# A change to a kernel

A Trainium2 kernel in Tile for eight cores. Each change is traced through the code before it is run; then its result is given, and at the end why.

## The reference

~~~python
import numpy as np
import jax
import jax.numpy as jnp
def _softmax(x, axis=-1):
    return jax.nn.softmax(x, axis=axis)
def _gelu(x):
    return jax.nn.gelu(x, approximate=True)
def _silu(x):
    return jax.nn.silu(x)
def _sigmoid(x):
    return jax.nn.sigmoid(x)
def _layernorm(x, axis=-1, eps=1e-05):
    m = jnp.mean(x, axis=axis, keepdims=True)
    v = jnp.var(x, axis=axis, keepdims=True)
    return (x - m) / jnp.sqrt(v + eps)
def _scatter_add(tgt, idx, src, axis=0):
    return tgt.at[idx].add(src)
def _segment_sum(src, seg, n):
    return jax.ops.segment_sum(src, seg, n)
kernel_name = 'mk_rec_standalone_d1_rec_r8_cf7125'
def setup_float32(seed: int=0):
    np.random.seed(seed)
    _w = jnp.asarray
    def _rec_inputs():
        import jax
        import jax.numpy as jnp
        _rk = jax.random.key(0)
        r_x = -0.000292821 + 1.00034 * jax.random.normal(jax.random.fold_in(_rk, 1), (2048, 32, 64), jnp.float32)
        return r_x
    r_x = _rec_inputs()
    def _L0_rec_setup():
        import itertools
        import jax, jax.numpy as jnp
        import numpy as np
        N_DIM = 32
        EMB = 64
        PAIRS = np.array(list(itertools.combinations(range(N_DIM), 2)))
        IDX_I = jnp.asarray(PAIRS[:, 0])
        IDX_J = jnp.asarray(PAIRS[:, 1])
        key = jax.random.key(0)
        k1, k2 = jax.random.split(key)
        x = jax.random.normal(k1, (256, N_DIM, EMB), dtype=jnp.float32)
        W = jax.random.normal(k2, (len(PAIRS), EMB, EMB), dtype=jnp.float32) * (1.0 / np.sqrt(EMB))
        return {'x': x, 'W': W}
    _L0_rec_all = _L0_rec_setup()
    _L0_rec_in = {k: v for k, v in _L0_rec_all.items() if k in ('W',)}
    del _L0_rec_all
    return {'r_x': r_x, 'L0_rec_W': _L0_rec_in['W']}
def reference_float32(r_x, L0_rec_W):
    import jax
    import jax.numpy as jnp
    def _L0_rec_ref(x, W):
        import itertools
        import jax, jax.numpy as jnp
        import numpy as np
        N_DIM = 32
        EMB = 64
        PAIRS = np.array(list(itertools.combinations(range(N_DIM), 2)))
        IDX_I = jnp.asarray(PAIRS[:, 0])
        IDX_J = jnp.asarray(PAIRS[:, 1])
        xi = x[:, IDX_I]
        xj = x[:, IDX_J]
        out = jnp.einsum('bpe,pfe->bpf', xi, W) * xj
        return out
    y = _L0_rec_ref(r_x, L0_rec_W)
    return y
_drawn_inputs = setup_float32
def setup_float32(seed=0):
    import zlib
    import numpy as np
    out = dict(_drawn_inputs(seed))
    spreads = {}
    factors = {}
    for name, (base, spread) in spreads.items():
        noise = np.random.default_rng([zlib.crc32(name.encode()), seed]).standard_normal(out[name].shape)
        drawn = base * np.exp(spread * noise) if base else spread * noise
        out[name] = jnp.asarray(drawn.astype(out[name].dtype))
    for name, factor in factors.items():
        out[name] = (out[name] * factor).astype(out[name].dtype)
    return out
def setup_inputs():
    return {k: jnp.asarray(v).astype(jnp.bfloat16) for k, v in setup_float32(0).items()}
def reference(**inputs):
    out = reference_float32(**{k: v.astype(jnp.float32) for k, v in inputs.items()})
    return jax.tree.map(lambda v: v.astype(jnp.bfloat16), out)
~~~

## The kernel

This version passes the check below.

~~~python
from concourse import bass, mybir
from concourse.libnrt import (
    PhysicalAddress,
    get_dma_mask_from_physical,
    logical_to_physical_core_id,
)
from concourse.masks import make_identity
BF = mybir.dt.bfloat16
F32 = mybir.dt.float32
GROUPS = [list(range(8))]
ND, EMB, NPAIR = 32, 64, 496
PAIRS = [(i, j) for i in range(ND) for j in range(i + 1, ND)]
WAVES = (range(1, 2), range(2, 4), range(4, 8))
WAVE_OF = {r: q for q, rs in enumerate(WAVES) for r in rs}
def input_shard_spec():
    return {"r_x": (("core_a", "core_b", "hbm"), None, None)}
def _segments(p0, n):
    segs = []
    k = 0
    while k < n:
        i, j = PAIRS[p0 + k]
        m = 1
        while k + m < n and PAIRS[p0 + k + m][0] == i:
            m += 1
        segs.append((k, m, i, j))
        k += m
    return segs
def kernel(tc, ins, outs):
    nc = tc.nc
    ET = mybir.EngineType
    x, w = ins["r_x"], ins["L0_rec_W"]
    out = outs[0]
    NG = NPAIR // 16
    wv = w.rearrange("(s p) f e -> s (p f) e", p=8)
    outv = out.rearrange("(t b) p f -> t b (p f)", b=128)
    BATCHES = [(0, 1), (1, 1)] + [(g, min(4, NG - g)) for g in range(2, NG, 4)]
    batch_of = {g: (b, g - g0) for b, (g0, n) in enumerate(BATCHES) for g in range(g0, g0 + n)}
    ROUNDS = [(0, 1, 0), (1, 1, 0), (0, 2, 1)]
    for g in range(2, NG, 2):
        ROUNDS += [(g, min(2, NG - g), 0), (g, min(2, NG - g), 1)]
    ship = {2: 2}
    for b in range(3, len(BATCHES)):
        ship[ROUNDS.index((BATCHES[b - 1][0], 2, 1))] = b
    with (
        tc.sbuf_pool(name="const", bufs=1) as const,
        tc.sbuf_pool(name="wload", bufs=2) as wload,
        tc.sbuf_pool(name="prodp", bufs=4) as prodp,
        tc.sbuf_pool(name="recvp", bufs=3) as recvp,
        tc.psum_pool(name="pst", bufs=2) as pst,
        tc.psum_pool(name="psm", bufs=6) as psm,
        tc.manual_schedule(engines={ET.PE, ET.SP, ET.Activation, ET.DVE}),
    ):
        stage = {}
        def stage_tile(b):
            if b < 2:
                stage[b] = const.tile([128, 2, 4, EMB], BF, name=f"wn{b}")
            else:
                stage[b] = wload.tile([128, 8, 4, EMB], BF, name="wn")
            return stage[b]
        def fetch_w(b, engine, **kw):
            g0, n = BATCHES[b]
            engine.dma_start(
                out=stage[b][:, 0 : 2 * n],
                in_=wv[2 * g0 : 2 * g0 + 2 * n].rearrange("s (q a) e -> q s a e", a=4),
                **kw,
            )
        tiny = const.tile([128, 8], F32, name="tiny")
        nc.vector.memset(tiny[:], 0.0)
        warm = const.tile([128, 512], BF, name="warm")
        nc.vector.memset(warm[:].bitcast(F32), 0.0)
        nc.scalar.copy(tiny[:, 4:8], tiny[:, 0:4])
        ident = const.tile([128, 128], BF, name="ident")
        make_identity(nc, ident[:])
        xn = [const.tile([128, ND, EMB], BF, name=f"xn{t}") for t in range(2)]
        stage_tile(0)
        stage_tile(1)
        fetch_w(0, nc.sync)
        nc.sync.dma_start(out=xn[0][:, 0:17, :], in_=x[0:128, 0:17, :])
        nc.sync.dma_start(out=xn[0][:, 17:ND, :], in_=x[0:128, 17:ND, :])
        fetch_w(1, nc.sync)
        nc.sync.dma_start(out=xn[1][:], in_=x[128:256, :, :])
        is_root = nc.sync.partition_id() == 0
        not_root = nc.scalar.partition_id() != 0
        for b in (2, 3):
            stage_tile(b)
            nc.vector.memset(stage[b][:].rearrange("p s a e -> p (s a e)").bitcast(F32), 0.0)
        fetch_w(2, nc.scalar, cond=not_root)
        for _ in range(3):
            ps = psm.tile([128, 512], F32, name="ps_m")
            nc.tensor.matmul(ps[:], warm[:, 0:128], warm[:], start=True, stop=True)
        xT = [const.tile([128, ND, 128], BF, name=f"xT{t}") for t in range(2)]
        have_xT = set()
        def need_xT(t, i):
            if (t, i) in have_xT:
                return
            have_xT.add((t, i))
            ps = pst.tile([128, 128], BF, name="ps_t")
            for h in range(2):
                nc.tensor.transpose(
                    ps[64 * h : 64 * h + 64, :], xn[t][:, i, :], ident[:]
                )
            if i < 2:
                nc.vector.tensor_copy(xT[t][:, i, :], ps[:])
            else:
                nc.scalar.copy(xT[t][:, i, :], ps[:])
        wT = [
            const.tile([128, n, 512], BF, name=f"wT{b}") for b, (_, n) in enumerate(BATCHES)
        ]
        def make_wT(b):
            for k in range(BATCHES[b][1]):
                ps = pst.tile([128, 4, 128], BF, name="ps_t")
                for a in range(4):
                    for h in range(2):
                        nc.tensor.transpose(
                            ps[64 * h : 64 * h + 64, a, :],
                            stage[b][:, 2 * k + h, a, :],
                            ident[:],
                        )
                nc.scalar.copy(wT[b][:, k, :].rearrange("p (q a) -> p a q", a=4), ps[:])
        def compute(t, g0, ng, prod):
            for g in range(g0, g0 + ng):
                b, gk = batch_of[g]
                for h in range(2):
                    p0 = g * 16 + h * 8
                    for i in sorted({PAIRS[p0 + k][0] for k in range(8)}):
                        need_xT(t, i)
                    ps = psm.tile([128, 512], F32, name="ps_m")
                    sl = slice(64 * h, 64 * h + 64)
                    for k, m, i, j in _segments(p0, 8):
                        nc.tensor.matmul(
                            ps[:, k * 64 : (k + m) * 64],
                            xT[t][sl, i, :],
                            wT[b][sl, gk, k * 64 : (k + m) * 64],
                            start=True,
                            stop=True,
                        )
                    for k, m, i, j in _segments(p0, 8):
                        o = (g - g0) * 1024 + h * 512 + k * 64
                        nc.vector.tensor_tensor(
                            out=prod[:, o : o + m * 64],
                            in0=ps[:, k * 64 : (k + m) * 64],
                            in1=xn[t][:, j : j + m, :].rearrange("b j f -> b (j f)"),
                            op=mybir.AluOpType.mult,
                        )
        live = {}
        def exchange(rnd):
            g0, ng, t = ROUNDS[rnd]
            n = ng * 1024
            prod = prodp.tile([128, 2048], BF, name="prod")
            recv = recvp.tile([128, 7, 2048], BF, name="recv")
            live[rnd] = (prod, recv)
            compute(t, g0, ng, prod)
            wb = ship.get(rnd)
            if wb is not None:
                make_wT(wb)
                if wb + 1 < len(BATCHES):
                    if wb + 1 not in stage:
                        stage_tile(wb + 1)
                    fetch_w(wb + 1, nc.scalar, cond=not_root)
            shared = [recv[:]] + ([wT[wb][:]] if wb is not None else [])
            with tc.collective(
                replica_groups=GROUPS,
                shared_outs=shared,
                sems=4 if wb is not None else 3,
                stream=f"s{rnd % 3}",
                alternate_barrier_sems=True,
            ) as cc:
                for arm in tc.SwitchCoreId([ET.Pool], n=256):
                    rank = arm.logical % 8
                    base = arm.logical - rank
                    phys = [
                        logical_to_physical_core_id(
                            base + r, arm.node_id_4, trn_type="TRN2"
                        )
                        for r in range(8)
                    ]
                    masks = [get_dma_mask_from_physical(p, phys[0]) for p in phys]
                    if rank == 0:
                        cc.wait_entry_barrier(synchronizes=shared)
                        if wb is not None:
                            cc.wait_inc(
                                cc.sems[3],
                                bin(masks[1]).count("1"),
                                acquire=[wT[wb][:]],
                            )
                        for q, rs in enumerate(WAVES):
                            cc.wait_inc(
                                cc.sems[q],
                                sum(bin(masks[r]).count("1") for r in rs),
                                acquire=[recv[:, rs[0] - 1 : rs[-1], :]],
                            )
                        continue
                    pa = PhysicalAddress.from_phys(phys[0], node_id=arm.node_id_4)
                    to = dict(
                        pid=pa.pnc, routing_id=pa.rid, dma_engine_mask=masks[rank]
                    )
                    cc.remote_dma(
                        recv[:, rank - 1, 0:n],
                        prod[:, 0:n],
                        remote_sem=cc.sems[WAVE_OF[rank]],
                        **to,
                    )
                    if wb is not None and rank == 1:
                        cc.remote_dma(
                            wT[wb][:], wT[wb][:], remote_sem=cc.sems[3], **to
                        )
        def store_own(rnd, pieces=1):
            g0, ng, t = ROUNDS[rnd]
            step = ng * 1024 // pieces
            for o in range(0, ng * 1024, step):
                c = g0 * 1024 + o
                nc.sync.dma_start(
                    out=outv[t, :, c : c + step],
                    in_=live[rnd][0][:, o : o + step],
                    cond=is_root,
                )
        def store_wave(rnd, q):
            g0, ng, t = ROUNDS[rnd]
            n, c = ng * 1024, g0 * 1024
            for r in WAVES[q]:
                nc.sync.dma_start(
                    out=outv[2 * r + t, :, c : c + n],
                    in_=live[rnd][1][:, r - 1, 0:n],
                    cond=is_root,
                )
        make_wT(0)
        exchange(0)
        store_own(0, 2)
        make_wT(1)
        exchange(1)
        store_own(1)
        store_wave(0, 0)
        exchange(2)
        store_wave(0, 1)
        store_wave(1, 0)
        store_own(2)
        store_wave(1, 1)
        store_wave(0, 2)
        store_wave(2, 0)
        store_wave(2, 1)
        store_wave(1, 2)
        store_wave(2, 2)
        for rnd in range(3, len(ROUNDS)):
            exchange(rnd)
            store_own(rnd)
            for q in range(3):
                store_wave(rnd, q)
~~~

## The check

Each version is built for the chip and then run in the instruction-level simulator with its race detector on. The run must end, and the outputs must be finite and agree with the reference within bounds. A version can fail by a data race, a semaphore race, a deadlock, NaN or inf, wrong values, a read of memory that it has not written, or a refusal by the build. The simulator fills memory that was never written with NaN and refuses most reads of bytes that still belong to an earlier tile. Tile gives a tile its slot at its first write; tiles of one tag take their slots in the order in which the code first writes them, while other ready work may be reordered; a deadlock over slots is found when the kernel is built.

## Change 1, to the kernel above

~~~diff
--- before.py
+++ after.py
@@ -30,67 +30,70 @@
     ET = mybir.EngineType
     x, w = ins["r_x"], ins["L0_rec_W"]
     out = outs[0]
-    NG = NPAIR // 16
+    NU = NPAIR // 8
     wv = w.rearrange("(s p) f e -> s (p f) e", p=8)
     outv = out.rearrange("(t b) p f -> t b (p f)", b=128)
-    BATCHES = [(0, 1), (1, 1)] + [(g, min(4, NG - g)) for g in range(2, NG, 4)]
-    batch_of = {g: (b, g - g0) for b, (g0, n) in enumerate(BATCHES) for g in range(g0, g0 + n)}
-    ROUNDS = [(0, 1, 0), (1, 1, 0), (0, 2, 1)]
-    for g in range(2, NG, 2):
-        ROUNDS += [(g, min(2, NG - g), 0), (g, min(2, NG - g), 1)]
-    ship = {2: 2}
-    for b in range(3, len(BATCHES)):
-        ship[ROUNDS.index((BATCHES[b - 1][0], 2, 1))] = b
+    BATCHES = [(0, 6)] + [(u, 8) for u in range(6, NU, 8)]
+    batch_of = {u: (b, u - u0) for b, (u0, n) in enumerate(BATCHES) for u in range(u0, u0 + n)}
+    ROUNDS = [(0, 1, 0), (1, 3, 0), (0, 4, 1), (4, 2, 0), (4, 2, 1)]
+    for u in range(6, NU, 4):
+        ROUNDS += [(u, 4, 0), (u, 4, 1)]
+    ship = {3: 1}
+    for b in range(2, len(BATCHES)):
+        ship[ROUNDS.index((BATCHES[b - 1][0], 4, 1))] = b
     with (
         tc.sbuf_pool(name="const", bufs=1) as const,
         tc.sbuf_pool(name="wload", bufs=2) as wload,
-        tc.sbuf_pool(name="prodp", bufs=4) as prodp,
-        tc.sbuf_pool(name="recvp", bufs=3) as recvp,
+        tc.sbuf_pool(name="wtp", bufs=3) as wtp,
+        tc.sbuf_pool(name="prodp", bufs=5) as prodp,
+        tc.sbuf_pool(name="recvp", bufs=4) as recvp,
         tc.psum_pool(name="pst", bufs=2) as pst,
         tc.psum_pool(name="psm", bufs=6) as psm,
         tc.manual_schedule(engines={ET.PE, ET.SP, ET.Activation, ET.DVE}),
     ):
-        stage = {}
-        def stage_tile(b):
-            if b < 2:
-                stage[b] = const.tile([128, 2, 4, EMB], BF, name=f"wn{b}")
-            else:
-                stage[b] = wload.tile([128, 8, 4, EMB], BF, name="wn")
-            return stage[b]
-        def fetch_w(b, engine, **kw):
-            g0, n = BATCHES[b]
+        stage = {0: const.tile([128, 6, 4, EMB], BF, name="wn0")}
+        wT = {0: const.tile([128, 6, 256], BF, name="wT0")}
+        def fetch_w(b, k0, k1, engine, **kw):
+            u0 = BATCHES[b][0]
             engine.dma_start(
-                out=stage[b][:, 0 : 2 * n],
-                in_=wv[2 * g0 : 2 * g0 + 2 * n].rearrange("s (q a) e -> q s a e", a=4),
+                out=stage[b][:, k0:k1],
+                in_=wv[u0 + k0 : u0 + k1].rearrange("s (q a) e -> q s a e", a=4),
                 **kw,
             )
+        def fetch_x(t, i0, i1):
+            nc.sync.dma_start(
+                out=xn[t][:, i0:i1, :], in_=x[128 * t : 128 * t + 128, i0:i1, :]
+            )
+        xn = [const.tile([128, ND, EMB], BF, name=f"xn{t}") for t in range(2)]
         tiny = const.tile([128, 8], F32, name="tiny")
         nc.vector.memset(tiny[:], 0.0)
         warm = const.tile([128, 512], BF, name="warm")
         nc.vector.memset(warm[:].bitcast(F32), 0.0)
         nc.scalar.copy(tiny[:, 4:8], tiny[:, 0:4])
+        fetch_x(0, 0, 1)
+        fetch_w(0, 0, 1, nc.scalar)
+        fetch_w(0, 1, 2, nc.scalar)
+        fetch_x(0, 1, 9)
+        fetch_w(0, 2, 4, nc.scalar)
+        fetch_x(0, 9, 17)
+        fetch_x(0, 17, ND)
+        fetch_x(1, 0, 17)
+        fetch_x(1, 17, ND)
+        fetch_w(0, 4, 6, nc.sync)
         ident = const.tile([128, 128], BF, name="ident")
         make_identity(nc, ident[:])
-        xn = [const.tile([128, ND, EMB], BF, name=f"xn{t}") for t in range(2)]
-        stage_tile(0)
-        stage_tile(1)
-        fetch_w(0, nc.sync)
-        nc.sync.dma_start(out=xn[0][:, 0:17, :], in_=x[0:128, 0:17, :])
-        nc.sync.dma_start(out=xn[0][:, 17:ND, :], in_=x[0:128, 17:ND, :])
-        fetch_w(1, nc.sync)
-        nc.sync.dma_start(out=xn[1][:], in_=x[128:256, :, :])
         is_root = nc.sync.partition_id() == 0
         not_root = nc.scalar.partition_id() != 0
-        for b in (2, 3):
-            stage_tile(b)
-            nc.vector.memset(stage[b][:].rearrange("p s a e -> p (s a e)").bitcast(F32), 0.0)
-        fetch_w(2, nc.scalar, cond=not_root)
+        for b, eng in ((1, nc.vector), (2, nc.gpsimd)):
+            stage[b] = wload.tile([128, 8, 4, EMB], BF, name="wn")
+            eng.memset(stage[b][:].rearrange("p s a e -> p (s a e)").bitcast(F32), 0.0)
+        fetch_w(1, 0, 8, nc.scalar, cond=not_root)
         for _ in range(3):
             ps = psm.tile([128, 512], F32, name="ps_m")
             nc.tensor.matmul(ps[:], warm[:, 0:128], warm[:], start=True, stop=True)
         xT = [const.tile([128, ND, 128], BF, name=f"xT{t}") for t in range(2)]
         have_xT = set()
-        def need_xT(t, i):
+        def need_xT(t, i, copy=None):
             if (t, i) in have_xT:
                 return
             have_xT.add((t, i))
@@ -99,90 +102,83 @@
                 nc.tensor.transpose(
                     ps[64 * h : 64 * h + 64, :], xn[t][:, i, :], ident[:]
                 )
-            if i < 2:
-                nc.vector.tensor_copy(xT[t][:, i, :], ps[:])
-            else:
-                nc.scalar.copy(xT[t][:, i, :], ps[:])
-        wT = [
-            const.tile([128, n, 512], BF, name=f"wT{b}") for b, (_, n) in enumerate(BATCHES)
-        ]
-        def make_wT(b):
-            for k in range(BATCHES[b][1]):
-                ps = pst.tile([128, 4, 128], BF, name="ps_t")
-                for a in range(4):
-                    for h in range(2):
-                        nc.tensor.transpose(
-                            ps[64 * h : 64 * h + 64, a, :],
-                            stage[b][:, 2 * k + h, a, :],
-                            ident[:],
-                        )
-                nc.scalar.copy(wT[b][:, k, :].rearrange("p (q a) -> p a q", a=4), ps[:])
-        def compute(t, g0, ng, prod):
-            for g in range(g0, g0 + ng):
-                b, gk = batch_of[g]
+            (copy or nc.scalar.copy)(xT[t][:, i, :], ps[:])
+        def make_wT(b, k0, n):
+            ps = pst.tile([128, n, 2, 128], BF, name="ps_t")
+            for k in range(n):
+                for m in range(2):
+                    nc.tensor.transpose(
+                        ps[:, k, m, :],
+                        stage[b][:, k0 + k, 2 * m : 2 * m + 2, :].rearrange("q a e -> q (a e)"),
+                        ident[:],
+                    )
+            nc.scalar.copy(
+                wT[b][:, k0 : k0 + n, :].rearrange("p k (q m) -> p k m q", m=2), ps[:]
+            )
+        def project(t, u, ps, lo=0, hi=8):
+            b, uk = batch_of[u]
+            for k, m, i, j in _segments(u * 8 + lo, hi - lo):
+                k += lo
                 for h in range(2):
-                    p0 = g * 16 + h * 8
-                    for i in sorted({PAIRS[p0 + k][0] for k in range(8)}):
-                        need_xT(t, i)
-                    ps = psm.tile([128, 512], F32, name="ps_m")
                     sl = slice(64 * h, 64 * h + 64)
-                    for k, m, i, j in _segments(p0, 8):
-                        nc.tensor.matmul(
-                            ps[:, k * 64 : (k + m) * 64],
-                            xT[t][sl, i, :],
-                            wT[b][sl, gk, k * 64 : (k + m) * 64],
-                            start=True,
-                            stop=True,
-                        )
-                    for k, m, i, j in _segments(p0, 8):
-                        o = (g - g0) * 1024 + h * 512 + k * 64
-                        nc.vector.tensor_tensor(
-                            out=prod[:, o : o + m * 64],
-                            in0=ps[:, k * 64 : (k + m) * 64],
-                            in1=xn[t][:, j : j + m, :].rearrange("b j f -> b (j f)"),
-                            op=mybir.AluOpType.mult,
-                        )
+                    nc.tensor.matmul(
+                        ps[:, k * 64 : (k + m) * 64].rearrange("b (c two) -> b two c", two=2)[:, h, :],
+                        xT[t][sl, i, :],
+                        wT[b][sl, uk, k * 32 : (k + m) * 32],
+                        start=True,
+                        stop=True,
+                    )
+        def scale(t, u, ps, prod, o, lo=0, hi=8):
+            for k, m, i, j in _segments(u * 8 + lo, hi - lo):
+                k += lo
+                nc.vector.tensor_tensor(
+                    out=prod[:, o + k * 64 : o + (k + m) * 64],
+                    in0=ps[:, k * 64 : (k + m) * 64],
+                    in1=xn[t][:, j : j + m, :].rearrange("b j f -> b (j f)"),
+                    op=mybir.AluOpType.mult,
+                )
+        def new_psm():
+            return psm.tile([128, 512], F32, name="ps_m")
+        def new_prod():
+            return prodp.tile([128, 2048], BF, name="prod")
+        def compute(t, u0, nu, prod):
+            for u in range(u0, u0 + nu):
+                for i in sorted({PAIRS[u * 8 + k][0] for k in range(8)}):
+                    need_xT(t, i)
+                ps = new_psm()
+                project(t, u, ps)
+                scale(t, u, ps, prod, (u - u0) * 512)
         live = {}
-        def exchange(rnd):
-            g0, ng, t = ROUNDS[rnd]
-            n = ng * 1024
-            prod = prodp.tile([128, 2048], BF, name="prod")
+        def open_round(stream, shared, sems):
+            return tc.collective(
+                replica_groups=GROUPS,
+                shared_outs=shared,
+                sems=sems,
+                stream=stream,
+                alternate_barrier_sems=True,
+            )
+        def arms():
+            for arm in tc.SwitchCoreId([ET.Pool], n=256):
+                rank = arm.logical % 8
+                base = arm.logical - rank
+                phys = [
+                    logical_to_physical_core_id(base + r, arm.node_id_4, trn_type="TRN2")
+                    for r in range(8)
+                ]
+                masks = [get_dma_mask_from_physical(p, phys[0]) for p in phys]
+                pa = PhysicalAddress.from_phys(phys[0], node_id=arm.node_id_4)
+                yield rank, masks, dict(
+                    pid=pa.pnc, routing_id=pa.rid, dma_engine_mask=masks[rank]
+                )
+        def send(rnd, prod):
+            u0, nu, t = ROUNDS[rnd]
+            n = nu * 512
             recv = recvp.tile([128, 7, 2048], BF, name="recv")
             live[rnd] = (prod, recv)
-            compute(t, g0, ng, prod)
-            wb = ship.get(rnd)
-            if wb is not None:
-                make_wT(wb)
-                if wb + 1 < len(BATCHES):
-                    if wb + 1 not in stage:
-                        stage_tile(wb + 1)
-                    fetch_w(wb + 1, nc.scalar, cond=not_root)
-            shared = [recv[:]] + ([wT[wb][:]] if wb is not None else [])
-            with tc.collective(
-                replica_groups=GROUPS,
-                shared_outs=shared,
-                sems=4 if wb is not None else 3,
-                stream=f"s{rnd % 3}",
-                alternate_barrier_sems=True,
-            ) as cc:
-                for arm in tc.SwitchCoreId([ET.Pool], n=256):
-                    rank = arm.logical % 8
-                    base = arm.logical - rank
-                    phys = [
-                        logical_to_physical_core_id(
-                            base + r, arm.node_id_4, trn_type="TRN2"
-                        )
-                        for r in range(8)
-                    ]
-                    masks = [get_dma_mask_from_physical(p, phys[0]) for p in phys]
+            with open_round(f"s{rnd % 4}", [recv[:]], 24 if rnd == 0 else 3) as cc:
+                for rank, masks, to in arms():
                     if rank == 0:
-                        cc.wait_entry_barrier(synchronizes=shared)
-                        if wb is not None:
-                            cc.wait_inc(
-                                cc.sems[3],
-                                bin(masks[1]).count("1"),
-                                acquire=[wT[wb][:]],
-                            )
+                        cc.wait_entry_barrier(synchronizes=[recv[:]])
                         for q, rs in enumerate(WAVES):
                             cc.wait_inc(
                                 cc.sems[q],
@@ -190,57 +186,106 @@
                                 acquire=[recv[:, rs[0] - 1 : rs[-1], :]],
                             )
                         continue
-                    pa = PhysicalAddress.from_phys(phys[0], node_id=arm.node_id_4)
-                    to = dict(
-                        pid=pa.pnc, routing_id=pa.rid, dma_engine_mask=masks[rank]
-                    )
                     cc.remote_dma(
                         recv[:, rank - 1, 0:n],
                         prod[:, 0:n],
                         remote_sem=cc.sems[WAVE_OF[rank]],
                         **to,
                     )
-                    if wb is not None and rank == 1:
-                        cc.remote_dma(
-                            wT[wb][:], wT[wb][:], remote_sem=cc.sems[3], **to
+        def ship_w(b):
+            wT[b] = wtp.tile([128, 8, 256], BF, name="wT")
+            for k in range(0, 8, 2):
+                make_wT(b, k, 2)
+            if b + 1 < len(BATCHES):
+                if b + 1 not in stage:
+                    stage[b + 1] = wload.tile([128, 8, 4, EMB], BF, name="wn")
+                fetch_w(b + 1, 0, 8, nc.scalar, cond=not_root)
+            with open_round("w", [wT[b][:]], 1) as cc:
+                for rank, masks, to in arms():
+                    if rank == 0:
+                        cc.wait_entry_barrier(synchronizes=[wT[b][:]])
+                        cc.wait_inc(
+                            cc.sems[0], bin(masks[1]).count("1"), acquire=[wT[b][:]]
                         )
-        def store_own(rnd, pieces=1):
-            g0, ng, t = ROUNDS[rnd]
-            step = ng * 1024 // pieces
-            for o in range(0, ng * 1024, step):
-                c = g0 * 1024 + o
-                nc.sync.dma_start(
-                    out=outv[t, :, c : c + step],
-                    in_=live[rnd][0][:, o : o + step],
-                    cond=is_root,
-                )
+                    elif rank == 1:
+                        cc.remote_dma(wT[b][:], wT[b][:], remote_sem=cc.sems[0], **to)
+                    else:
+                        cc.wait_entry_barrier(synchronizes=[])
+        def exchange(rnd):
+            u0, nu, t = ROUNDS[rnd]
+            prod = new_prod()
+            compute(t, u0, nu, prod)
+            send(rnd, prod)
+            if rnd in ship:
+                ship_w(ship[rnd])
+        def store_own(rnd, lo=0, hi=None):
+            u0, nu, t = ROUNDS[rnd]
+            hi = nu * 512 if hi is None else hi
+            c = u0 * 512
+            nc.sync.dma_start(
+                out=outv[t, :, c + lo : c + hi],
+                in_=live[rnd][0][:, lo:hi],
+                cond=is_root,
+            )
         def store_wave(rnd, q):
-            g0, ng, t = ROUNDS[rnd]
-            n, c = ng * 1024, g0 * 1024
+            u0, nu, t = ROUNDS[rnd]
+            n, c = nu * 512, u0 * 512
             for r in WAVES[q]:
                 nc.sync.dma_start(
                     out=outv[2 * r + t, :, c : c + n],
                     in_=live[rnd][1][:, r - 1, 0:n],
                     cond=is_root,
                 )
-        make_wT(0)
-        exchange(0)
-        store_own(0, 2)
-        make_wT(1)
-        exchange(1)
-        store_own(1)
+        need_xT(0, 0, nc.vector.tensor_copy)
+        make_wT(0, 0, 1)
+        make_wT(0, 1, 1)
+        prod0, prod1 = new_prod(), new_prod()
+        acc0, acc1, acc2, acc3 = (new_psm() for _ in range(4))
+        project(0, 0, acc0, 0, 4)
+        project(0, 0, acc0, 4, 8)
+        scale(0, 0, acc0, prod0, 0, 0, 4)
+        scale(0, 0, acc0, prod0, 0, 4, 8)
+        send(0, prod0)
+        make_wT(0, 2, 1)
+        project(0, 1, acc1)
+        scale(0, 1, acc1, prod1, 0)
+        make_wT(0, 3, 1)
+        need_xT(0, 1)
+        project(0, 2, acc2)
+        scale(0, 2, acc2, prod1, 512)
+        need_xT(1, 0)
+        project(0, 3, acc3)
+        scale(0, 3, acc3, prod1, 1024)
+        need_xT(1, 1)
+        send(1, prod1)
+        exchange(2)
+        make_wT(0, 4, 2)
+        exchange(3)
+        exchange(4)
+        store_own(0, 0, 256)
+        store_own(0, 256, 512)
+        store_own(1, 0, 512)
         store_wave(0, 0)
-        exchange(2)
+        store_own(1, 512, 1024)
         store_wave(0, 1)
+        store_own(1, 1024, 1536)
+        store_wave(0, 2)
         store_wave(1, 0)
         store_own(2)
         store_wave(1, 1)
-        store_wave(0, 2)
         store_wave(2, 0)
+        store_wave(1, 2)
+        store_own(3)
+        store_wave(3, 0)
         store_wave(2, 1)
-        store_wave(1, 2)
+        store_own(4)
+        store_wave(4, 0)
         store_wave(2, 2)
-        for rnd in range(3, len(ROUNDS)):
+        store_wave(3, 1)
+        store_wave(4, 1)
+        store_wave(3, 2)
+        store_wave(4, 2)
+        for rnd in range(5, len(ROUNDS)):
             exchange(rnd)
             store_own(rnd)
             for q in range(3):
~~~

### Trace

1. Hunks, in order.
 - Constants: work unit becomes 8 pairs (NU=62); new BATCHES, ROUNDS, `ship`.
 - Pools: new `wtp` (3), `prodp` 4 to 5, `recvp` 3 to 4.
 - Loads: `stage[0]`/`wT[0]` in const, piecewise `fetch_w`/`fetch_x`; one staging memset moves to GpSimd.
 - `need_xT`: takes a copy function.
 - `make_wT`: 128-wide transposes, tag `ps_t`, layout of `wT` changes.
 - `project`/`scale` replace the inside of `compute`: both halves h now write one `ps_m` tile with step 2.
 - Collectives: `send` on streams s0..s3 (24 semaphores for round 0), `ship_w` on stream "w".
 - Main sequence: first five rounds are issued before any store.

2. Tables by hand. BATCHES = (0,6),(6,8),(14,8),...,(54,8), which is 8 entries ending at 62. ROUNDS 0..4 cover units 0..5 for t=0 (0; 1-3; 4-5) and t=1 (0-3; 4-5). After them u=6 gives rounds 5,6, u=10 gives 7,8, and the last u=58 gives four units, ending at 62. `ship`: 3 to batch 1, first used in round 5; 6 to batch 2, first used in round 9; 10 to batch 3, and so on. From batch 1 on, every batch is shipped before its first use.

3. Weight layout. Stage holds row 4q+a at [q, s, a, e]. The transpose of `2 * m : 2 * m + 2` puts row 4q+2m+a' on partition 64a'+e, column q. The copy `"p k (q m) -> p k m q"` stores it at column c=2q+m. Thus partition half h holds row 2c+h. For pairs k to k+m the columns are 32k to 32(k+m), and the output view `"b (c two) -> b two c"` at h is column 2c+h. The mapping is exact for the first unit, and for a unit with two segments such as unit 3 (pairs 24..31, where pair 31 is i=1).

4. Are the transposes legal? Output is bf16 from bf16, unit step, 128 columns at offsets of 256 bytes, so each pair fills an aligned word. The largest `ps_t` tile is 2·2·128·2 = 1024 bytes, within a bank. Banks: 2 + 6 = 8. Nothing breaks here.

5. Who writes before the first read? Unit 0 needs j=1..8, loaded by `fetch_x(0, 1, 9)`. Units 1-3 need i=0 and 1; `need_xT(0, 1)` precedes `project(0, 3, acc3)`. Weights 0..3 are made singly and 4,5 by `make_wT(0, 4, 2)` before `exchange(3)`. The root skips `fetch_w(1...)`, but both `wload` slots got a memset, so its `make_wT` reads zeros, later replaced by rank 1's shipment under `acquire=[wT[b][:]]`.

6. Space per partition: xn 8192, xT 16384, wn0 3072, wT0 3072, warm 1024, ident 256, tiny small, wload 8192, wtp 12288, prodp 20480, recvp 4·28672 = 114688. The total is about 188 thousand bytes, against roughly 208 KiB usable. There is room.

7. Slots: can round 4 get a `recv`? It needs round 0's slot, released after `store_wave(0, 0..2)`. Those stores are later in the code but on SP, where only loads and stores dependent on rounds 0 and 1 precede them. Round 0's stores need only round 0's arrivals. Round 5 needs recv[1], whose `store_wave(1, 2)` comes before any store of rounds 3 and 4 on SP. Round 6 needs recv[2], behind `store_wave(4, 0)`, which needs only earlier slots. `prod` number 5 needs `store_own(0)`. No cycle appears in the printed lines.

8. Stream "w": rank 0 waits on the barrier and on rank 1's increments; ranks 2..7 call `wait_entry_barrier(synchronizes=[])`; rank 1 sends. All eight ranks have an arm. wT[4] takes wT[1]'s slot in round 14, after wT[1]'s last use in round 8. The reason for 24 semaphores in round 0 lies inside `tc.collective`, which is not printed; nothing printed shows an excess over the 256 on the core, of which some are reserved.

9. The matmul order in `project`. For unit 0, lo=0: k=0, m=4, then h=0 and h=1:
 - h=0: `xT[t][0:64, 0, :]` and `wT[0][0:64, 0, 0:128]` into even columns of acc0's first 256.
 - h=1: `xT[t][64:128, 0, :]` and the matching weights into odd columns of the same range.
 Does the flag destroy the neighbour? `start=True` clears bits over the bank, not data, and each element is written once without accumulating, so the values alone survive.

10. Which part of the array does each use? The row tile follows the operands' start partition: 0 for h=0, 64 for h=1, each with K=64. These are two different row tiles of the array. Both write one `ps_m` tile, 2 KiB, one bank, on all four quadrants. In the removed code each h had its own `ps = psm.tile(...)`, so adjacent row tiles never shared a bank; that separation went with the removed block.

11. Does anything order the two? Both are TensorE instructions on one tile, so Tile leaves them to queue order. The Trainium skill's PSUM page states that different row tiles may not access the same PSUM bank at the same time, that software must synchronise them, and that two such writes to one bank and quadrant raise PSUM_COLLISION at 4 or more fp32 columns per matmul. Its TensorE page says that small-K matmuls in distinct row groups run concurrently, starting about 4 ns apart. Starting and ending in program order does not stop overlap of streams 128 columns long. Nothing in `project` waits between h=0 and h=1.

12. Extent: every unit has the pair of writes, with 32 to 256 columns per matmul. Unit 0 meets it at its first two real matmuls, and each later segment repeats it. The warm-up matmuls use K=128 and do not matter.

13. Remaining: `scale` reads each accumulator after its projections, ordered by Tile on DVE against PE; GpSimd's memset targets SBUF; the strided fp32 output is legal though slow. These hold.

14. Forecast. Mapping, space, slots and first writes stand. The one fault found is the pair of unordered writes from row tiles 0 and 64 into the same bank, present from `project(0, 0, acc0, 0, 4)` on. The expected first failure is a PSUM bank conflict, counted as a data race. The remaining doubt is whether the simulator models concurrent row tiles; if it does not, the values are right and the version would pass.

Verdict before the run: it fails with a data race (chance of passing: 36 in 100).

### Result

The version failed with a data race.

~~~text
concourse.bass_interp.WorkerRaceCondition: Worker process crashed during simulation: 1 (exit code 1), 2 (exit code 1), 3 (exit code 1), 4 (exit code 1), 5 (exit code 1), 6 (exit code 1), 7 (exit code 1), 8 (exit code 1)
Worker 1 raised bass_rust.PsumBankConflict: PSUM bank conflict (core 0): PE WRITE(ps_m_172) and the earlier PE WRITE(ps_m_172) both use PSUM bank 3, partitions 0-31, and nothing orders them: the earlier instruction is PE instruction #20 and engine PE is only synchronized with PE instructions through #14. PSUM collision: two Tensor Engine matmuls from different row tiles (stationary operands at SBUF partitions 0 and 64, tiling mode 64x128) write the same PSUM bank quadrant (partitions 0-127 and 0-127) without ordering. The PE array runs different row tiles of one tiling mode concurrently; on tr [cut]
Prior Instruction I-176 :  PE Matmult wait:S[Activation_88]>=2 out=[dt.float32@ps_m_172_set:[[512, 128], [2, 128]]] in=[dt.bfloat16@wT0_118_set:[[1536, 64], [1, 128]], dt.bfloat16@xT0_156_set:[[4096, 64], [1, 128]]] start_tensor_calc=True stop_tensor_calc=True tile_size=(64, 128) tile_position=(0, 0) ldweights=False  layer=timed_kernel
Current Instruction I-177 :  PE Matmult out=[dt.float32@ps_m_172_set+1:[[512, 128], [2, 128]]] in=[dt.bfloat16@wT0_118_set+98304:[[1536, 64], [1, 128]], dt.bfloat16@xT0_156_set+262144:[[4096, 64], [1, 128]]] start_tensor_calc=True stop_tensor_calc=True tile_size=(64, 128) tile_position=(64, 0) ldweights=False  layer=timed_kernel
Prior Instruction Traceback:
File "kernel.py", line 244, in kernel
project(0, 0, acc0, 0, 4)
File "kernel.py", line 124, in project
nc.tensor.matmul(
~~~

## Trying a fix

Step 11 already found this fault. I-176 at tile_position=(0, 0) and I-177 at (64, 0) are the h=0 and h=1 matmuls of project(0, 0, acc0, 0, 4), both in ps_m_172, bank 3. Each half needs its own PSUM tile; scale can restore the interleaving.

~~~diff
--- before.py
+++ after.py
@@ -123,5 +123,5 @@
                     sl = slice(64 * h, 64 * h + 64)
                     nc.tensor.matmul(
-                        ps[:, k * 64 : (k + m) * 64].rearrange("b (c two) -> b two c", two=2)[:, h, :],
+                        ps[h][:, k * 32 : (k + m) * 32],
                         xT[t][sl, i, :],
                         wT[b][sl, uk, k * 32 : (k + m) * 32],
@@ -132,12 +132,15 @@
             for k, m, i, j in _segments(u * 8 + lo, hi - lo):
                 k += lo
-                nc.vector.tensor_tensor(
-                    out=prod[:, o + k * 64 : o + (k + m) * 64],
-                    in0=ps[:, k * 64 : (k + m) * 64],
-                    in1=xn[t][:, j : j + m, :].rearrange("b j f -> b (j f)"),
-                    op=mybir.AluOpType.mult,
-                )
+                dst = prod[:, o + k * 64 : o + (k + m) * 64]
+                xj = xn[t][:, j : j + m, :].rearrange("b j f -> b (j f)")
+                for h in range(2):
+                    nc.vector.tensor_tensor(
+                        out=dst.rearrange("b (c two) -> b two c", two=2)[:, h, :],
+                        in0=ps[h][:, k * 32 : (k + m) * 32],
+                        in1=xj.rearrange("b (c two) -> b two c", two=2)[:, h, :],
+                        op=mybir.AluOpType.mult,
+                    )
         def new_psm():
-            return psm.tile([128, 512], F32, name="ps_m")
+            return [psm.tile([128, 512], F32, name="ps_m") for _ in range(2)]
         def new_prod():
             return prodp.tile([128, 2048], BF, name="prod")
~~~

Live tiles never share a bank, so row tiles 0 and 64 write apart, and scale puts row 2c+h back at column 2c+h. Six slots hold three pairs; acc3 reuses banks only after earlier scales, which precede it on DVE, so no slot cycle arises. PSUM stays at eight banks and SBUF is unchanged. The main doubt is a second fault in the new collectives, never reached by the first run. Chance of passing: 77 in 100.

The patched version passed the check.

The pass confirms the cause: with one PSUM tile per half, the conflict is gone and no second fault shows. It was not run on a chip. The patch cures the fault without a wait between the two halves. It gives up the interleaved accumulator: each segment now takes two `tensor_tensor` calls at step 2, and the six slots hold three units, not six. No other place needs mending: the transposes in `need_xT` and `make_wT` read all 128 partitions, so they do not use separate row tiles.

## Why change 1 failed

The deciding rule is on the Trainium skill's PSUM page: different row tiles may not write one bank quadrant at the same time, and software must order them. Disjoint columns do not help. Before the change, `ps = psm.tile(...)` inside the `h` loop gave each half its own bank. A chip would be harmed: the page reports error 1004 at 4 or more fp32 columns per matmul, and `project` writes at least 32.

The trace in hindsight. The forecast of the change was right, and steps 10 and 11 decided it. Step 12 placed the first pair correctly, and step 9 gives its 128 columns.

One false step: 8, "rank 0 waits on the barrier and on rank 1's increments". `cc.wait_inc` only declares the count; the later reads and writes of `wT[b]` wait for it.

Step 8 left open why round 0 takes 24 semaphores; the patched version passes with that count, which shows it to be accepted but does not give the reason. Step 14's doubt is settled: the detector does model concurrent row tiles. The weight layout of step 3 and the tables of step 2 are borne out by the patched version, which keeps them and passes. The space sum of step 6 recounts correctly too (187,648 bytes and 32 more for `tiny`).

To carry over. When a change merges accumulators of matmuls whose operands start at different partitions (0 and 64 here), check that no two row tiles of one tiling mode write one PSUM bank quadrant without an ordering wait or an explicit drain, even where their columns are disjoint.
